# A change to a kernel

A Trainium2 kernel in raw Bass. Each change is traced through the code before it is run; then its result is given, and at the end why.

## The inputs

From the reference program:

~~~python
kernel_name = 'mk_conv_seq_d2_conv_nchw256_r2_9fb0ec'
_drawn_inputs = setup_inputs
def setup_inputs(seed: int=0):
    np.random.seed(seed)
    _w = jnp.asarray
    def _rec_inputs():
        import jax
        import jax.numpy as jnp
        _gk = jax.random.key(seed)
        x = 7.22e-05 + 1 * jax.random.normal(jax.random.fold_in(_gk, 1), (8, 128, 32, 32), jnp.float32)
        return x
    x = _rec_inputs()
    def _L0_conv_setup():
        import jax, jax.numpy as jnp
        import numpy as np
        C = 128
        C_BAR = C // 8
        key = jax.random.key(seed)
        ks = jax.random.split(key, 8)
        B, H, W = (8, 32, 32)
        s = lambda fan_in: 1.0 / np.sqrt(fan_in)
        x = jax.random.normal(ks[0], (B, C, H, W), dtype=jnp.float32)
        Wf = jax.random.normal(ks[1], (C_BAR, C), dtype=jnp.float32) * s(C)
        bf = jax.random.normal(ks[2], (C_BAR,), dtype=jnp.float32) * 0.01
        Wg = jax.random.normal(ks[3], (C_BAR, C), dtype=jnp.float32) * s(C)
        bg = jax.random.normal(ks[4], (C_BAR,), dtype=jnp.float32) * 0.01
        Wh = jax.random.normal(ks[5], (C, C), dtype=jnp.float32) * s(C)
        bh = jax.random.normal(ks[6], (C,), dtype=jnp.float32) * 0.01
        gamma = jnp.full((1,), 0.5, dtype=jnp.float32)
        return {'x': x, 'Wf': Wf, 'bf': bf, 'Wg': Wg, 'bg': bg, 'Wh': Wh, 'bh': bh, 'gamma': gamma}
    _L0_conv_all = _L0_conv_setup()
    _L0_conv_in = {k: v for k, v in _L0_conv_all.items() if k in ('Wf', 'bf', 'Wg', 'bg', 'Wh', 'bh', 'gamma')}
    del _L0_conv_all
    def _L1_conv_setup():
        import jax, jax.numpy as jnp
        import numpy as np
        NUM_GROUPS = 32
        NUM_FEATURES = 128
        EPS = 1e-05
        key = jax.random.key(seed)
        x = jax.random.normal(key, (32, NUM_FEATURES, 32, 32), dtype=jnp.float32)
        gamma = jnp.ones((NUM_FEATURES,), jnp.float32)
        beta = jnp.zeros((NUM_FEATURES,), jnp.float32)
        return {'x': x, 'gamma': gamma, 'beta': beta}
    _L1_conv_all = _L1_conv_setup()
    _L1_conv_in = {k: v for k, v in _L1_conv_all.items() if k in ('gamma', 'beta')}
    del _L1_conv_all
    return {'x': x, 'L0_conv_Wf': _L0_conv_in['Wf'], 'L0_conv_bf': _L0_conv_in['bf'], 'L0_conv_Wg': _L0_conv_in['Wg'], 'L0_conv_bg': _L0_conv_in['bg'], 'L0_conv_Wh': _L0_conv_in['Wh'], 'L0_conv_bh': _L0_conv_in['bh'], 'L0_conv_gamma': _L0_conv_in['gamma'], 'L1_conv_gamma': _L1_conv_in['gamma'], 'L1_conv_beta': _L1_conv_in['beta']}
def setup_inputs(seed=0):
    import zlib
    import numpy as np
    out = dict(_drawn_inputs(seed))
    spreads = {'L1_conv_gamma': (1.0, 0.2), 'L1_conv_beta': (0.0, 0.1)}
    factors = {'L0_conv_bf': 5.102, 'L0_conv_bg': 8.0, 'L0_conv_bh': 3.777}
    for name, (base, spread) in spreads.items():
        noise = np.random.default_rng([zlib.crc32(name.encode()), seed]).standard_normal(out[name].shape)
        drawn = base * np.exp(spread * noise) if base else spread * noise
        out[name] = jnp.asarray(drawn.astype(out[name].dtype))
    for name, factor in factors.items():
        out[name] = (out[name] * factor).astype(out[name].dtype)
    return out
~~~

## The kernel

This version passes the check below.

~~~python
from contextlib import ExitStack
import numpy as np
import concourse.bass as bass
from concourse import mybir
F32 = mybir.dt.float32
F32R = mybir.dt.float32r
BF16 = mybir.dt.bfloat16
U32 = mybir.dt.uint32
ALU = mybir.AluOpType
ACT = mybir.ActivationFunctionType
AX_X = mybir.AxisListType.X
P = 128
BANK = 512
E_SLOTS = 4
PARTNERS = 3
NORM_FLOOR = 1e-12
GN_EPS = 1e-5
WARM_UPS = 8
WFG, BFG, NMASK, GAMMA, GNG, GNB, WHT = 0, 128, 129, 130, 131, 132, 133
BH, IDENT, IOTA, WIDE = WHT + 128, WHT + 256, WHT + 384, WHT + 512
def build(nc, x, wide, out):
    B, C, N = x.shape
    T = N // P
    H = N // BANK
    KP = 4 * 16
    assert C == P and B % 2 == 0 and T % E_SLOTS == 0
    with ExitStack() as ctx:
        def sb(name, shape, dt=F32):
            return ctx.enter_context(nc.sbuf_tensor(name, shape, dt))
        def ps(name, shape):
            return ctx.enter_context(nc.psum_tensor(name, shape, F32))
        def sem(name):
            return ctx.enter_context(nc.semaphore(name))
        x_all = sb("x_all", [P, B, N])
        y_all = sb("y_all", [P, B, N])
        x_cur = sb("x_cur", [P, N])
        wd = sb("wd", [P, WIDE])
        warm = sb("warm", [P, BANK], BF16)
        fg32 = sb("fg32", [P, N])
        fg_neg = sb("fg_neg", [P, N], F32R)
        f_parts = [sb(f"f_parts{i}", [P, N], F32R) for i in range(2)]
        g_parts = [sb(f"g_parts{i}", [P, N], F32R) for i in range(2)]
        values = [sb(f"values{i}", [P, T, P]) for i in range(2)]
        probs = [sb(f"probs{i}", [P, N]) for i in range(E_SLOTS)]
        vnorm = [sb(f"vnorm{i}", [P, P]) for i in range(E_SLOTS)]
        nmax = sb("nmax", [P, T])
        rsum = sb("rsum", [P, T])
        rinv = sb("rinv", [P, T])
        squares = sb("squares", [P, N])
        y_cur = sb("y_cur", [P, N])
        yT = sb("yT", [P, T, 2 * P], F32R)
        gram_high = sb("gram_high", [P, P])
        gram_rows = sb("gram_rows", [P, P])
        sums = sb("sums", [P, H, B])
        last_sq = sb("last_sq", [P, H])
        stats = sb("stats", [P, 2 * B])
        nsq = sb("nsq", [P, B])
        rnorm = sb("rnorm", [P, B])
        mhalf = sb("mhalf", [P, B])
        cos = sb("cos", [P, P])
        half_cos = sb("half_cos", [P, P])
        half_mean = sb("half_mean", [P, P])
        nabs = sb("nabs", [P, P])
        top = sb("top", [P, 8])
        top_at = sb("top_at", [P, 8], U32)
        top_f = sb("top_f", [P, 8])
        member = [sb(f"member{i}", [P, P]) for i in range(PARTNERS)]
        memberT = sb("memberT", [P, P])
        mom = sb("mom", [P, 2 * B])
        msq = sb("msq", [P, B])
        var = sb("var", [P, B])
        inv = sb("inv", [P, B])
        scl = sb("scl", [P, B])
        msc = sb("msc", [P, B])
        shf = sb("shf", [P, B])
        s_ps = [ps(f"s_ps{i}", [P, N]) for i in range(2)]
        o_ps = ps("o_ps", [P, N])
        w_ps = ps("w_ps", [P, N])
        head_in = [sem("head_in0"), sem("head_in1")]
        x_in = [sem("x_in0"), sem("x_in1")]
        table_in = sem("table_in")
        wfg_in = sem("wfg_in")
        const_in = sem("const_in")
        cur_in = sem("cur_in")
        warm_set = sem("warm_set")
        halves_set = sem("halves_set")
        zeros_set = sem("zeros_set")
        fg_proj = sem("fg_proj")
        fg_copied = sem("fg_copied")
        neg_ready = sem("neg_ready")
        g_ready = sem("g_ready")
        f_ready = sem("f_ready")
        f_head = sem("f_head")
        v_proj = sem("v_proj")
        v_ready = sem("v_ready")
        scores = sem("scores")
        max_ready = sem("max_ready")
        exp_done = sem("exp_done")
        rinv_ready = sem("rinv_ready")
        vn_ready = sem("vn_ready")
        probs_used = sem("probs_used")
        y_ready = sem("y_ready")
        y_kept = sem("y_kept")
        sq_ready = sem("sq_ready")
        sums_ready = sem("sums_ready")
        nsq_ready = sem("nsq_ready")
        rnorm_ready = sem("rnorm_ready")
        yT_made = sem("yT_made")
        yT_high = sem("yT_high")
        yT_ready = sem("yT_ready")
        gram_made = sem("gram_made")
        gram_half = sem("gram_half")
        gram_scaled = sem("gram_scaled")
        gram_turned = sem("gram_turned")
        gram_added = sem("gram_added")
        half_turned = sem("half_turned")
        tail = sem("tail")
        member_T = sem("member_T")
        memberT_ready = sem("memberT_ready")
        mom_made = sem("mom_made")
        var_ready = sem("var_ready")
        inv_ready = sem("inv_ready")
        shift_ready = sem("shift_ready")
        v_out = sem("v_out")
        a_out = sem("a_out")
        stored = sem("stored")
        ident = wd[:, IDENT:IDENT + P]
        halves = [slice(h * BANK, (h + 1) * BANK) for h in range(H)]
        TH = T // H
        L = B - 1
        ACT_IMAGES = [b for b in range(B) if b % 3 == 2]
        VEC_IMAGES = [b for b in range(B) if b % 3 != 2]
        def image(stack, b):
            return stack[:, bass.ds(b, 1), :].rearrange("p a n -> p (a n)")
        def run_stages(engine, stage):
            stage(0, 0, first=True, previous=False, turn=False)
            stage(1, 1, turn=False)
            with engine.Fori(0, B // 2 - 2) as i:
                stage(2 * i + 2, 0, x_count=16 * i + 32)
                stage(2 * i + 3, 1, x_count=16 * i + 32)
            stage(B - 2, 0, load_ahead=False, x_count=8 * B)
            stage(B - 1, 1, project=False)
        block = ctx.enter_context(nc.Block())
        @block.sync
        def _(sp):
            def load(b, par):
                sp.dma_start(x_all[:, b, :], x[b]).then_inc(x_in[par], 16)
            def stage(b, par, first=False, previous=True, turn=True, project=True, load_ahead=True, x_count=16):
                if project:
                    sp.wait_ge(v_proj, H * (b + 1))
                    sp.wait_ge(x_in[1 - par], x_count)
                    sp.dma_start(x_cur[:, :], x_all[:, b + 1, :]).then_inc(cur_in, 16)
                    if load_ahead:
                        load(b + 2, par)
                if previous:
                    sp.wait_ge(y_ready, H * b)
                    sp.dma_start(y_all[:, b - 1, :], y_cur[:, :]).then_inc(y_kept, 16)
            for h in range(H):
                sp.dma_start(x_all[:, 0, halves[h]], x[0][:, halves[h]]).then_inc(head_in[h], 16)
            load(1, 1)
            run_stages(sp, stage)
            for n, b in enumerate(VEC_IMAGES):
                sp.wait_ge(v_out, n + 1)
                sp.dma_start(out[b], y_all[:, b, :]).then_inc(stored, 16)
            sp.wait_ge(stored, 16 * B)
        @block.gpsimd
        def _(pool):
            nc.gpsimd.memset(mhalf[:, :], -0.5).then_inc(halves_set, 1)
            pool.wait_ge(halves_set, 1)
            def parts_f(b):
                for h in range(H):
                    pool.wait_ge(neg_ready, H * b + h + 1)
                    if b >= 2:
                        pool.wait_ge(scores, T * (b - 1))
                    nc.gpsimd.tensor_tensor(f_parts[b % 2][0:KP, halves[h]], fg32[0:KP, halves[h]],
                                            fg_neg[0:KP, halves[h]].bitcast(F32), ALU.add).then_inc(f_ready, 1)
            for b in range(B):
                if b == 0:
                    parts_f(1)
                if b + 2 < B:
                    parts_f(b + 2)
                if b < L:
                    pool.wait_ge(sq_ready, b + 1)
                else:
                    pool.wait_ge(sums_ready, 1)
                nc.gpsimd.tensor_scalar(nsq[:, b:b + 1], stats[:, b + B:b + B + 1], NORM_FLOOR ** 2, None,
                                        ALU.max).then_inc(nsq_ready, 1)
                pool.wait_ge(nsq_ready, b + 1)
                nc.gpsimd.tensor_tensor(rnorm[:, b:b + 1], nsq[:, b:b + 1], mhalf[:, 0:1],
                                        ALU.pow).then_inc(rnorm_ready, 1)
            pool.wait_ge(table_in, 1)
            pool.wait_ge(var_ready, 1)
            nc.gpsimd.tensor_tensor(inv[:, :], var[:, :], mhalf[:, :], ALU.pow).then_inc(inv_ready, 1)
        @block.scalar
        def _(act):
            act.dma_start(wd[:, 0:WHT], wide[:, 0:WHT]).then_inc(wfg_in, 16)
            act.dma_start(wd[:, WHT:WIDE], wide[:, WHT:WIDE]).then_inc(const_in, 16)
            act.wait_ge(halves_set, 1)
            nc.scalar.activation(inv[:, 0:1], mhalf[:, 0:1], ACT.Exp).then_inc(table_in, 1)
            def copy_fg(b, h):
                act.wait_ge(fg_proj, H * b + h + 1)
                nc.scalar.activation(fg32[:, halves[h]], w_ps[:, halves[h]], ACT.Identity,
                                     bias=wd[:, BFG:BFG + 1]).then_inc(fg_copied, 1)
                act.wait_ge(fg_copied, H * b + h + 1)
                nc.scalar.activation(fg_neg[:, halves[h]], fg32[:, halves[h]], ACT.Copy,
                                     scale=wd[:, NMASK:NMASK + 1]).then_inc(neg_ready, 1)
            def exp(g, t, fresh=False):
                act.wait_ge(max_ready, g + 1)
                if not fresh:
                    act.wait_ge(probs_used, g + 1 - E_SLOTS)
                nc.scalar.activation(probs[t % E_SLOTS][:, :], s_ps[t % 2][:, :], ACT.Exp,
                                     bias=nmax[:, t % T:t % T + 1],
                                     accum_out=rsum[:, t % T:t % T + 1]).then_inc(exp_done, 1)
            def stage(b, par, first=False, previous=True, turn=True, project=True, load_ahead=True, x_count=16):
                for t in range(T):
                    if project or t + 2 < T:
                        exp(b * T + t + 2, t + 2, fresh=first and t + 2 < E_SLOTS)
                    if t == 0 and previous:
                        act.wait_ge(y_ready, H * b)
                        nc.scalar.activation(squares[:, :], y_cur[:, :], ACT.Square,
                                             accum_out=stats[:, bass.ds(b - 1 + B, 1)]).then_inc(sq_ready, 1)
                    if t == 1 and project:
                        act.wait_ge(g_ready, H * (b + 1))
                        if first:
                            act.wait_ge(f_head, H)
                        else:
                            act.wait_ge(f_ready, H * b)
                        copy_fg(b + 1, 0)
                    if t == 2 and project:
                        copy_fg(b + 1, 1)
                    if t == 3 and previous:
                        act.wait_ge(yT_made, b)
                        nc.scalar.activation(yT[:, :, 0:P], w_ps[:, :].rearrange("p (t c) -> p t c", c=P),
                                             ACT.Copy).then_inc(yT_high, 1)
            act.wait_ge(wfg_in, 16)
            for h in range(H):
                copy_fg(0, h)
            exp(0, 0, fresh=True)
            exp(1, 1, fresh=True)
            run_stages(act, stage)
            act.wait_ge(y_ready, H * L + 1)
            nc.scalar.activation(squares[:, halves[0]], y_all[:, L, halves[0]], ACT.Square,
                                 accum_out=last_sq[:, 0:1]).then_inc(sq_ready, 1)
            act.wait_ge(gram_made, L)
            for h in range(H):
                act.wait_ge(yT_made, L + 1 + h)
                nc.scalar.activation(yT[:, h * TH:(h + 1) * TH, 0:P],
                                     s_ps[h][:, halves[0]].rearrange("p (t c) -> p t c", c=P),
                                     ACT.Copy).then_inc(yT_high, 1)
            act.wait_ge(y_ready, H * B)
            nc.scalar.activation(squares[:, halves[1]], y_all[:, L, halves[1]], ACT.Square,
                                 accum_out=last_sq[:, 1:2]).then_inc(sq_ready, 1)
            act.wait_ge(shift_ready, 1)
            act.wait_ge(y_kept, 16 * L)
            for n, b in enumerate(ACT_IMAGES):
                nc.scalar.activation(y_all[:, b, :], y_all[:, b, :], ACT.Identity, bias=shf[:, b:b + 1],
                                     scale=scl[:, b:b + 1]).then_inc(a_out, 1)
                act.wait_ge(a_out, n + 1)
                act.dma_start(out[b], y_all[:, b, :]).then_inc(stored, 16)
        @block.vector
        def _(dve):
            def row_max(g, t):
                dve.wait_ge(scores, g + 1)
                nc.vector.reduce_max(nmax[:, t % T:t % T + 1], s_ps[t % 2][:, :], AX_X,
                                     negate=True).then_inc(max_ready, 1)
            def normalise_values(g, t, par, fresh=False):
                dve.wait_ge(exp_done, g + 1)
                nc.vector.reciprocal(rinv[:, t:t + 1], rsum[:, t:t + 1]).then_inc(rinv_ready, 1)
                dve.wait_ge(rinv_ready, g + 1)
                if not fresh:
                    dve.wait_ge(probs_used, g + 1 - E_SLOTS)
                nc.vector.tensor_scalar(vnorm[t % E_SLOTS][:, :], values[par][:, t, :], rinv[:, t:t + 1], None,
                                        ALU.mult).then_inc(vn_ready, 1)
            def parts(to, rows, columns, done):
                nc.vector.tensor_tensor(to[0:KP, columns], fg32[rows, columns], fg_neg[rows, columns].bitcast(F32),
                                        ALU.add).then_inc(done, 1)
            f_rows, g_rows = slice(0, KP), slice(KP, P)
            def add_value_bias(b, par, h, source):
                dve.wait_ge(v_proj, H * b + h + 1)
                bias = wd[:, BH:BH + P].rearrange("p (a c) -> p a c", a=1).to_broadcast([P, TH, P])
                nc.vector.tensor_tensor(values[par][:, h * TH:(h + 1) * TH, :],
                                        source[:, halves[h]].rearrange("p (t c) -> p t c", c=P),
                                        bias, ALU.add).then_inc(v_ready, 1)
            def residual(b, first):
                dve.wait_ge(probs_used, T * (b + 1))
                if not first:
                    dve.wait_ge(y_kept, 16 * b)
                    dve.wait_ge(sq_ready, b)
                    dve.wait_ge(yT_made, b)
                for h in range(H):
                    nc.vector.scalar_tensor_tensor(y_cur[:, halves[h]], o_ps[:, halves[h]], wd[:, GAMMA:GAMMA + 1],
                                                   image(x_all, b)[:, halves[h]], ALU.mult, ALU.add,
                                                   accum_out=sums[:, h, bass.ds(b, 1)]).then_inc(y_ready, 1)
            def low_part(tiles, source):
                nc.vector.tensor_tensor(yT[:, tiles, P:2 * P], source.rearrange("p (t c) -> p t c", c=P),
                                        yT[:, tiles, 0:P].bitcast(F32), ALU.subtract).then_inc(yT_ready, 1)
            def scale_gram(b, product):
                dve.wait_ge(gram_made, b + 1)
                dve.wait_ge(rnorm_ready, b + 1)
                nc.vector.tensor_scalar(gram_high[:, :], product[:, 0:P], rnorm[:, bass.ds(b, 1)], 0.5,
                                        ALU.mult, ALU.mult).then_inc(gram_half, 1)
                dve.wait_ge(gram_half, b + 1)
                nc.vector.scalar_tensor_tensor(gram_rows[:, :], product[:, P:2 * P], rnorm[:, bass.ds(b, 1)],
                                               gram_high[:, :], ALU.mult, ALU.add).then_inc(gram_scaled, 1)
            def add_gram(b, turned):
                dve.wait_ge(gram_turned, b + 1)
                dve.wait_ge(gram_added, b + 1)
                nc.vector.scalar_tensor_tensor(half_cos[:, :], turned, rnorm[:, bass.ds(b, 1)], half_cos[:, :],
                                               ALU.mult, ALU.add).then_inc(gram_added, 1)
            def stage(b, par, first=False, previous=True, turn=True, project=True, load_ahead=True, x_count=16):
                for t in range(T):
                    if t == 0 and previous:
                        residual(b - 1, first=not turn)
                    if project or t + 2 < T:
                        row_max(b * T + t + 2, t + 2)
                    if project or t + 1 < T:
                        normalise_values(b * T + t + 1, (t + 1) % T, par if t + 1 < T else 1 - par,
                                         fresh=first and t + 1 < E_SLOTS)
                    if t == 1 and turn:
                        add_gram(b - 2, w_ps[:, BANK:BANK + P])
                    if t == 0 and turn:
                        scale_gram(b - 2, w_ps)
                    if t in (2, 3) and project:
                        dve.wait_ge(neg_ready, H * (b + 1) + t - 1)
                        parts(g_parts[1 - par], g_rows, halves[t - 2], g_ready)
                    if t in (4, 5) and previous:
                        h = t - 4
                        dve.wait_ge(yT_high, b)
                        low_part(slice(h * TH, (h + 1) * TH), w_ps[:, halves[h]])
                    if t in (6, 7) and project:
                        add_value_bias(b + 1, 1 - par, t - 6, w_ps)
            nc.vector.memset(warm[:, :], 0.0).then_inc(warm_set, 1)
            for i in range(2):
                nc.vector.memset(f_parts[i][KP:P, :].bitcast(F32), 0.0).then_inc(zeros_set, 1)
                nc.vector.memset(g_parts[i][KP:P, :].bitcast(F32), 0.0).then_inc(zeros_set, 1)
            nc.vector.memset(half_cos[:, :], 0.0).then_inc(gram_added, 1)
            dve.wait_ge(wfg_in, 16)
            for h in range(H):
                dve.wait_ge(neg_ready, h + 1)
                parts(g_parts[0], g_rows, halves[h], g_ready)
                if h == 0:
                    parts(f_parts[0], f_rows, halves[0], f_head)
            parts(f_parts[0], f_rows, halves[1], f_head)
            row_max(0, 0)
            row_max(1, 1)
            dve.wait_ge(const_in, 16)
            for h in range(H):
                add_value_bias(0, 0, h, o_ps)
            normalise_values(0, 0, 0, fresh=True)
            run_stages(dve, stage)
            dve.wait_ge(probs_used, T * B)
            for h in range(H):
                nc.vector.scalar_tensor_tensor(y_all[:, L, halves[h]], o_ps[:, halves[h]], wd[:, GAMMA:GAMMA + 1],
                                               x_all[:, L, halves[h]], ALU.mult, ALU.add,
                                               accum_out=sums[:, h, L:L + 1]).then_inc(y_ready, 1)
            scale_gram(L - 1, w_ps)
            for h in range(H):
                dve.wait_ge(yT_high, L + 1 + h)
                low_part(slice(h * TH, (h + 1) * TH), s_ps[h][:, halves[0]])
            add_gram(L - 1, w_ps[:, BANK:BANK + P])
            dve.wait_ge(sq_ready, L + 2)
            nc.vector.tensor_tensor(stats[:, 2 * B - 1:2 * B], last_sq[:, 0:1], last_sq[:, 1:2],
                                    ALU.add).then_inc(sums_ready, 1)
            dve.wait_ge(y_ready, H * B)
            nc.vector.tensor_tensor(stats[:, 0:B], sums[:, 0, :], sums[:, 1, :], ALU.add).then_inc(sums_ready, 1)
            scale_gram(L, o_ps)
            add_gram(L, o_ps[:, BANK:BANK + P])
            steps = [0]
            def step(instruction):
                steps[0] += 1
                instruction.then_inc(tail, 1)
                dve.wait_ge(tail, steps[0])
            dve.wait_ge(gram_added, B + 1)
            step(nc.vector.tensor_scalar(half_mean[:, :], half_cos[:, :], 1.0 / B, None, ALU.mult))
            dve.wait_ge(half_turned, 1)
            step(nc.vector.scalar_tensor_tensor(cos[:, :], s_ps[0][:, BANK:BANK + P], 1.0 / B, half_mean[:, :],
                                                ALU.mult, ALU.add))
            step(nc.vector.scalar_tensor_tensor(nabs[:, :], cos[:, :], -1.0, cos[:, :], ALU.mult, ALU.min))
            step(nc.vector.max(top[:, :], nabs[:, :]))
            step(nc.vector.max_index(top_at[:, :], top[:, :], nabs[:, :]))
            step(nc.vector.tensor_copy(top_f[:, :], top_at[:, :]))
            for k in range(PARTNERS):
                step(nc.vector.scalar_tensor_tensor(member[k][:, :], wd[:, IOTA:IOTA + P], top_f[:, k + 1:k + 2],
                                                    ident if k == 0 else member[k - 1][:, :],
                                                    ALU.is_equal, ALU.add))
            dve.wait_ge(member_T, 1)
            nc.vector.tensor_copy(memberT[:, :], w_ps[:, 0:P]).then_inc(memberT_ready, 1)
            dve.wait_ge(mom_made, 1)
            step(nc.vector.tensor_scalar(mom[:, :], o_ps[:, 0:2 * B], 1.0 / ((PARTNERS + 1) * N), None, ALU.mult))
            step(nc.vector.tensor_tensor(msq[:, :], mom[:, 0:B], mom[:, 0:B], ALU.mult))
            nc.vector.scalar_tensor_tensor(var[:, :], mom[:, B:2 * B], GN_EPS, msq[:, :], ALU.add,
                                           ALU.subtract).then_inc(var_ready, 1)
            dve.wait_ge(inv_ready, 1)
            step(nc.vector.tensor_scalar(scl[:, :], inv[:, :], wd[:, GNG:GNG + 1], None, ALU.mult))
            step(nc.vector.tensor_tensor(msc[:, :], mom[:, 0:B], scl[:, :], ALU.mult))
            nc.vector.tensor_scalar(shf[:, :], msc[:, :], -1.0, wd[:, GNB:GNB + 1], ALU.mult,
                                    ALU.add).then_inc(shift_ready, 1)
            dve.wait_ge(shift_ready, 1)
            dve.wait_ge(y_kept, 16 * L)
            for b in VEC_IMAGES:
                nc.vector.tensor_scalar(y_all[:, b, :], y_all[:, b, :], scl[:, b:b + 1], shf[:, b:b + 1],
                                        ALU.mult, ALU.add).then_inc(v_out, 1)
        @block.tensor
        def _(pe):
            def keep_warm(to):
                for _ in range(WARM_UPS):
                    nc.tensor.matmul(to[:, halves[0]], warm[:, 0:P], warm[:, :], start=True, stop=True)
            def project_fg(b, h):
                return nc.tensor.matmul(w_ps[:, halves[h]], wd[:, WFG:WFG + P], image(x_all, b)[:, halves[h]],
                                        start=True, stop=True)
            def project_values(source, to):
                for t in range(T):
                    last = nc.tensor.matmul(to[:, t * P:(t + 1) * P], source[:, t * P:(t + 1) * P],
                                            wd[:, WHT:WHT + P], start=True, stop=True)
                    if t % TH == TH - 1:
                        last.then_inc(v_proj, 1)
            def score(t, par):
                for h in halves:
                    last = nc.tensor.matmul(s_ps[t % 2][:, h], f_parts[par][:, t * P:(t + 1) * P],
                                            g_parts[par][:, h], start=True, stop=True)
                last.then_inc(scores, 1)
            def attend(g, t, after=None):
                pe.wait_ge(vn_ready, g + 1)
                for h in range(H):
                    if after is not None:
                        pe.wait_ge(y_ready, H * (after - 1) + h + 1)
                    last = nc.tensor.matmul(o_ps[:, halves[h]], vnorm[t % E_SLOTS][:, :],
                                            probs[t % E_SLOTS][:, halves[h]],
                                            start=(t == 0), stop=(t == T - 1))
                last.then_inc(probs_used, 1)
            def transposes(source, to, tiles, first=0):
                for t in tiles:
                    last = nc.tensor.transpose(to[:, (t - first) * P:(t - first + 1) * P], source[:, t * P:(t + 1) * P], ident)
                last.then_inc(yT_made, 1)
            def gram(to, tiles):
                for t in tiles:
                    last = nc.tensor.matmul(to[:, 0:2 * P], yT[:, t, 0:P], yT[:, t, :], start=(t == 0),
                                            stop=(t == T - 1))
                return last
            def turn_gram(b, to):
                pe.wait_ge(gram_scaled, b + 1)
                nc.tensor.transpose(to, gram_rows[:, :], ident).then_inc(gram_turned, 1)
            def stage(b, par, first=False, previous=True, turn=True, project=True, load_ahead=True, x_count=16):
                for t in range(T):
                    if project or t + 2 < T:
                        pe.wait_ge(exp_done, b * T + t + 1)
                        if t + 2 == T:
                            pe.wait_ge(g_ready, H * (b + 2))
                            pe.wait_ge(f_ready, H * b + 1)
                        if t == 2:
                            if first:
                                pe.wait_ge(f_head, H)
                            else:
                                pe.wait_ge(f_ready, H * b)
                        score((t + 2) % T, par if t + 2 < T else 1 - par)
                    if first and t == 0:
                        keep_warm(w_ps)
                    if t == 1 and turn:
                        turn_gram(b - 2, w_ps[:, BANK:BANK + P])
                    attend(b * T + t, t, b if t == 0 and previous else None)
                    if t == 1 and project:
                        if first:
                            pe.wait_ge(fg_copied, H)
                        pe.wait_ge(x_in[1 - par], x_count)
                        for h in range(H):
                            if h == 1 and turn:
                                pe.wait_ge(gram_added, b)
                            project_fg(b + 1, h).then_inc(fg_proj, 1)
                    if t == 3 and previous:
                        if project:
                            pe.wait_ge(fg_copied, H * (b + 2))
                        else:
                            pe.wait_ge(gram_added, b)
                        transposes(y_cur, w_ps, range(T))
                    if t == 5 and project:
                        if previous:
                            pe.wait_ge(yT_ready, H * b)
                        else:
                            pe.wait_ge(fg_copied, 2 * H)
                        pe.wait_ge(cur_in, 16 * (b + 1))
                        project_values(x_cur, w_ps)
                if previous:
                    if project:
                        pe.wait_ge(v_ready, H * (b + 2))
                    pe.wait_ge(yT_ready, H * b)
                    gram(w_ps, range(T)).then_inc(gram_made, 1)
            pe.wait_ge(warm_set, 1)
            keep_warm(o_ps)
            pe.wait_ge(wfg_in, 16)
            for h in range(H):
                pe.wait_ge(head_in[h], 16)
                project_fg(0, h).then_inc(fg_proj, 1)
            pe.wait_ge(const_in, 16)
            project_values(x_all[:, 0, :], o_ps)
            pe.wait_ge(zeros_set, 4)
            pe.wait_ge(g_ready, H)
            pe.wait_ge(f_head, 1)
            score(0, 0)
            score(1, 0)
            keep_warm(w_ps)
            run_stages(pe, stage)
            for h in range(H):
                pe.wait_ge(y_ready, H * L + 1 + h)
                transposes(y_all[:, L, :], s_ps[h], range(h * TH, (h + 1) * TH), first=h * TH)
                if h == 0:
                    turn_gram(L - 1, w_ps[:, BANK:BANK + P])
            for h in range(H):
                pe.wait_ge(yT_ready, H * L + 1 + h)
                last = gram(o_ps, range(h * TH, (h + 1) * TH))
            last.then_inc(gram_made, 1)
            turn_gram(L, o_ps[:, BANK:BANK + P])
            pe.wait_ge(gram_added, B + 1)
            nc.tensor.transpose(s_ps[0][:, BANK:BANK + P], half_cos[:, :], ident).then_inc(half_turned, 1)
            pe.wait_ge(tail, 6 + PARTNERS)
            nc.tensor.transpose(w_ps[:, 0:P], member[PARTNERS - 1][:, :], ident).then_inc(member_T, 1)
            pe.wait_ge(memberT_ready, 1)
            pe.wait_ge(sums_ready, 2)
            nc.tensor.matmul(o_ps[:, 0:2 * B], memberT[:, :], stats[:, :], start=True, stop=True).then_inc(mom_made, 1)
def kernel(x, L0_conv_Wf, L0_conv_bf, L0_conv_Wg, L0_conv_bg, L0_conv_Wh, L0_conv_bh, L0_conv_gamma,
           L1_conv_gamma, L1_conv_beta):
    import concourse.bacc as bacc
    from concourse.bass_utils import run_bass_kernel_spmd
    f32 = np.float32
    a = {k: np.asarray(v) for k, v in locals().items() if k.startswith(("x", "L"))}
    B, C, Hh, Ww = a["x"].shape
    CB = a["L0_conv_Wf"].shape[0]
    wide = np.zeros((P, WIDE), f32)
    wide[:, WFG:WFG + P] = np.concatenate([a["L0_conv_Wf"].T] * 4 + [a["L0_conv_Wg"].T] * 4, axis=1)
    wide[:, WHT:WHT + P] = a["L0_conv_Wh"].T
    wide[:, BH:BH + P] = a["L0_conv_bh"][None, :]
    wide[:, IDENT:IDENT + P] = np.eye(P, dtype=f32)
    wide[:, IOTA:IOTA + P] = np.arange(P, dtype=f32)[None, :]
    wide[:, BFG] = np.concatenate([a["L0_conv_bf"]] * 4 + [a["L0_conv_bg"]] * 4)
    low = np.repeat(np.array([0, 1, 0, 1, 0, 0, 1, 1], f32), CB)
    wide[:, NMASK] = np.where(low > 0, f32(-1), f32(0))
    wide[:, GAMMA] = a["L0_conv_gamma"][0]
    wide[:, GNG] = a["L1_conv_gamma"]
    wide[:, GNB] = a["L1_conv_beta"]
    arrays = {"x_dram": np.ascontiguousarray(a["x"].reshape(B, C, Hh * Ww)), "wide_dram": wide}
    nc = bacc.Bacc("TRN2", target_bir_lowering=False, num_devices=1)
    args = [nc.dram_tensor(k, v.shape, F32, kind="ExternalInput").ap() for k, v in arrays.items()]
    args.append(nc.dram_tensor("out_dram", (B, C, Hh * Ww), F32, kind="ExternalOutput").ap())
    build(nc, *args)
    r = run_bass_kernel_spmd(nc, [arrays], core_ids=[0])
    return r.results[0]["out_dram"].reshape(B, C, Hh, Ww)
~~~

## The check

Each version is built for the chip and then run in the instruction-level simulator with its race detector on. The run must end, and the outputs must be finite and agree with the reference within bounds. A version can fail by a data race, a semaphore race, a deadlock, NaN or inf, wrong values, a read of memory that it has not written, or a refusal by the build. The simulator fills memory that was never written with NaN and refuses most reads of bytes that still belong to an earlier tile. The race detector takes semaphore waits and drains, with what follows from them, as order. Queue order serves between TensorE's matmuls and transposes, except in the row-tile case below; on another engine it does not order a compute instruction's write after an earlier compute instruction's read, whatever the distance. It also counts as data races, when nothing orders them, two engines on one PSUM bank and 32-partition quadrant, reads included; two matmuls from different row tiles of one tiling mode into one bank and quadrant; and two Pool instructions in which different Q7 cores both read or both write the same 16 partitions, the cores being counted from each operand's start partition. A wait on an engine's compute instruction covers its earlier compute instructions. Most reads of SBUF or PSUM bytes last written under another tensor's name are refused, padding included.

## Change 1, to the kernel above

~~~diff
--- before.py
+++ after.py
@@ -316,7 +316,7 @@
                     if project or t + 1 < T:
                         normalise_values(b * T + t + 1, (t + 1) % T, par if t + 1 < T else 1 - par,
                                          fresh=first and t + 1 < E_SLOTS)
-                    if t == 1 and turn:
+                    if t == 2 and turn:
                         add_gram(b - 2, w_ps[:, BANK:BANK + P])
                     if t == 0 and turn:
                         scale_gram(b - 2, w_ps)
@@ -408,12 +408,11 @@
             def project_fg(b, h):
                 return nc.tensor.matmul(w_ps[:, halves[h]], wd[:, WFG:WFG + P], image(x_all, b)[:, halves[h]],
                                         start=True, stop=True)
-            def project_values(source, to):
-                for t in range(T):
+            def project_values(source, to, h):
+                for t in range(h * TH, (h + 1) * TH):
                     last = nc.tensor.matmul(to[:, t * P:(t + 1) * P], source[:, t * P:(t + 1) * P],
                                             wd[:, WHT:WHT + P], start=True, stop=True)
-                    if t % TH == TH - 1:
-                        last.then_inc(v_proj, 1)
+                last.then_inc(v_proj, 1)
             def score(t, par):
                 for h in halves:
                     last = nc.tensor.matmul(s_ps[t % 2][:, h], f_parts[par][:, t * P:(t + 1) * P],
@@ -455,9 +454,9 @@
                         score((t + 2) % T, par if t + 2 < T else 1 - par)
                     if first and t == 0:
                         keep_warm(w_ps)
+                    attend(b * T + t, t, b if t == 0 and previous else None)
                     if t == 1 and turn:
                         turn_gram(b - 2, w_ps[:, BANK:BANK + P])
-                    attend(b * T + t, t, b if t == 0 and previous else None)
                     if t == 1 and project:
                         if first:
                             pe.wait_ge(fg_copied, H)
@@ -473,15 +472,16 @@
                             pe.wait_ge(gram_added, b)
                         transposes(y_cur, w_ps, range(T))
                     if t == 5 and project:
-                        if previous:
-                            pe.wait_ge(yT_ready, H * b)
-                        else:
-                            pe.wait_ge(fg_copied, 2 * H)
                         pe.wait_ge(cur_in, 16 * (b + 1))
-                        project_values(x_cur, w_ps)
+                        for h in range(H):
+                            if previous:
+                                pe.wait_ge(yT_ready, H * (b - 1) + h + 1)
+                            else:
+                                pe.wait_ge(fg_copied, 2 * H)
+                            project_values(x_cur, w_ps, h)
                 if previous:
                     if project:
-                        pe.wait_ge(v_ready, H * (b + 2))
+                        pe.wait_ge(v_ready, H * (b + 1) + 1)
                     pe.wait_ge(yT_ready, H * b)
                     gram(w_ps, range(T)).then_inc(gram_made, 1)
             pe.wait_ge(warm_set, 1)
@@ -491,7 +491,8 @@
                 pe.wait_ge(head_in[h], 16)
                 project_fg(0, h).then_inc(fg_proj, 1)
             pe.wait_ge(const_in, 16)
-            project_values(x_all[:, 0, :], o_ps)
+            for h in range(H):
+                project_values(x_all[:, 0, :], o_ps, h)
             pe.wait_ge(zeros_set, 4)
             pe.wait_ge(g_ready, H)
             pe.wait_ge(f_head, 1)
~~~

### Trace

**Step 1. The hunks.**
- DVE `stage`: `add_gram(b - 2, w_ps[:, BANK:BANK + P])` moves from `t == 1` to `t == 2`. It reads w_ps bank 1, waits on `gram_turned` and `gram_added`, and increments `gram_added`.
- PE `project_values` takes `h`, issues four matmuls per call and increments `v_proj` once.
- PE `stage`: `turn_gram` at t = 1 goes behind `attend` (w_ps bank 1, `gram_scaled`, `gram_turned`).
- PE `stage` t = 5: the `cur_in` wait comes first, then each half waits `yT_ready, H * (b - 1) + h + 1` or `fg_copied, 2 * H`.
- PE stage end: the `v_ready` wait drops from H*(b+2) to H*(b+1)+1 before `gram(w_ps, ...)`.
- PE prologue: two calls of `project_values(..., o_ps, h)`.

The constants are N = 1024, T = 8, H = 2, TH = 4, B = 8. w_ps spans two banks: columns 0:512 in bank 0 and 512:1024 in bank 1.

**Step 2. Counts of `v_proj`.** Each call covers t = 0..3 or 4..7, and its last matmul increments once. The prologue makes 2 and each projecting stage 2 more, as before. SP's `v_proj, H * (b + 1)` before refilling `x_cur` therefore still means that both halves of the earlier projection are complete. DVE's `v_proj, H * b + h + 1` still names the matching half.

**Step 3. Does half 0 of the projection overwrite `yT` source data?** Stage 1: half 0 waits `yT_ready` ≥ 1, half 1 waits ≥ 2. The first increment is `low_part` over `w_ps[:, halves[0]]`, bank 0. The ACT copy of all of w_ps precedes it, since DVE waits `yT_high, b` first. Half 0 writes only bank 0 while DVE may read bank 1. Different banks do not collide by the Trainium skill's "PSUM — Partial Sum Buffer" page. A middle stage, b = 4, waits 7 and then 8, with the same pairing. In stage 0 both halves wait `fg_copied` ≥ 4, which covers both ACT reads of w_ps.

**Step 4. Does the weaker `v_ready` wait expose a bank?** `gram` writes columns 0:256, bank 0. At stage 1 the wait is 5: two for image 0, two for image 1, one for half 0 of image 2. That half was read from bank 0, so its read is finished. The half still being read is in bank 1, which `gram` does not touch. The next bank 1 writer in stage 2 is `turn_gram(0)`, behind `gram_scaled` ≥ 1. That increment comes from DVE after its stage 1 `add_value_bias` calls, and a wait on an engine's compute instruction covers its earlier compute instructions. At stage 7 there is no projection, so no `v_ready` wait is made. Closed.

**Step 5. `turn_gram` behind `attend`.** At stage 2, t = 1, `attend(17, 1)` waits `vn_ready` ≥ 18. DVE supplies this with `normalise_values(17, ...)` at its t = 0, before `scale_gram(0)`. That call needs `exp_done` ≥ 18 and `probs_used` ≥ 14, both reachable. `turn_gram(0)` then waits `gram_scaled` ≥ 1, given by DVE at t = 0 after `gram_made` ≥ 1 and `rnorm_ready` ≥ 1. This move alone holds nothing up.

**Step 6. Who releases `project_fg(b + 1, 1)`?** PE at t = 1 runs:
`if h == 1 and turn: pe.wait_ge(gram_added, b)`.
The memset of `half_cos` gives 1. Stages 0 and 1 have turn=False, so nothing more is added before stage 2. The first Fori trip (i = 0) calls `stage(2, 0, ...)` with turn=True, and PE needs `gram_added` ≥ 2. Only `add_gram(0)` supplies it, and that call is now in DVE's t = 2.

**Step 7. Can DVE reach that call?** DVE's order at t = 2 of stage 2 is `row_max(20, 4)`, `normalise_values(19, 3, ...)`, then `add_gram(0)`. The first begins with `dve.wait_ge(scores, g + 1)`, so `scores` ≥ 21.

PE's count of scores:
- The prologue issues scores 0 and 1, count 2.
- Stage 0 adds 8, count 10; stage 1 adds 8, count 18.
- Stage 2, t = 0: score 18, count 19.
- Stage 2, t = 1: score 19, count 20.
- Stage 2, t = 2: score 20, count 21.

The t = 1 iteration holds the wait of step 6, behind score 19 and in front of the t = 2 iteration. When PE stops there, `scores` can be at most 20.

**Step 8. The cycle.** PE waits for `gram_added` = 2, which DVE gives after `row_max(20, 4)`. DVE waits for `scores` = 21, which PE gives after `project_fg(3, 1)`. Each engine waits in its own stream, and neither can pass its wait. No other engine increments `scores` or `gram_added`. Before the change `add_gram` was in DVE's t = 1, behind `row_max(19, 3)` needing only 20, which PE had already issued. The move by one t turns a satisfiable wait into a closed cycle.

**Step 9. Other engines at that moment.** ACT waits at t = 2 for `max_ready` ≥ 21, or earlier in `copy_fg(3, 1)` for `fg_proj`; both depend on the stopped pair. Pool waits for `neg_ready` of a later half, and SP for later counts. None can free PE or DVE. The dependence has nothing to do with timing.

**Step 10. Could something fail earlier?** Stages 0 and 1 skip the moved gram calls and are covered for the split by steps 2 to 4. No new name or unwritten byte is read, operands are unchanged in kind, and no storage is added. The waits are spread over two engines inside loops, and no printed line shows a builder check that would refuse them. Even if the build found the cycle, the class would be the same.

**Step 11. Weighing.** The per-half projection and the lower `v_ready` count look ordered by bank. The moved `add_gram` gives a circular wait that is certain on every schedule, first met in stage 2. The run is expected to stop there with PE at `gram_added` ≥ 2 and DVE at `scores` ≥ 21.

Verdict before the run: it deadlocks (chance of passing: 2 in 100).

### Result

The version deadlocked.

~~~text
DeadlockException: Deadlock detected!
simulate(): machine quiescent with 7 timeline(s) still parked — deadlock:
  Core 0: DVE waits for PE, PE waits for DVE.
  The program has branches, so an instruction said to be still to come may never run.
  Core 0: DVE is stuck at I-813 (TensorReduce, kernel.py:264): scores (Sem119) is 20 and must be >= 21. PE I-1464 (Matmult, kernel.py:418) adds 1 on each pass of its loop, and PE is stuck in that loop at I-1964; 29 more instructions would add to it.
  Core 0: PE is stuck at I-1964 (FusedRegOps, just before kernel.py:409): gram_added (Sem138) is 1 and must be >= 2. DVE I-821 (TensorScalarPtr, kernel.py:308) would add 1, but comes 5 instructions after I-813, where DVE is stuck; 5 more instructions would add to it.
  Core 0: ACT is stuck at I-381 (RegisterAlu, just before kernel.py:211): max_ready (Sem120) is 20 and must be >= 21. DVE I-780 (TensorReduce, kernel.py:264) adds 1 on each pass of its loop, and DVE is stuck in that loop at I-813; 29 more instructions would add to it.
  Core 0: SP is stuck at I-119 (EventSemaphore, just before kernel.py:152): v_proj (Sem117) is 6 and must be >= 8. PE I-1565 (Matmult, kernel.py:413) would add 1, but comes 37 instructions after I-1964, where PE is stuck; 5 more instructions would add to it.
  Core 0: PL is stuck at I-186 (EventSemaphore, just before kernel.py:175): neg_ready (Sem113) is 7 and must be >= 8. ACT I-376 (Activation, kernel.py:205) adds 1 on each pass of its loop, and ACT is stuck in that loop at I-381; 5 more instructions would add to it.
~~~

## Trying a fix

Steps 6 to 8 found this fault: DVE is held in `row_max(20, 4)` with `scores` 20 of 21, while PE is held at `gram_added` 1 of 2 before `project_fg(3, 1)`. The line `if t == 2 and turn:` closes the cycle, so only that line is restored.

~~~diff
--- before.py
+++ after.py
@@ -317,5 +317,5 @@
                         normalise_values(b * T + t + 1, (t + 1) % T, par if t + 1 < T else 1 - par,
                                          fresh=first and t + 1 < E_SLOTS)
-                    if t == 2 and turn:
+                    if t == 1 and turn:
                         add_gram(b - 2, w_ps[:, BANK:BANK + P])
                     if t == 0 and turn:
~~~

DVE reaches `add_gram(0)` after `scores` 20 and `vn_ready` 19. PE's `attend(17, 1)` needs only `vn_ready` 18, so `turn_gram(0)` behind it still runs. The split projection and lower `v_ready` count, now first reached in the loop, are the remaining risk. Their halves lie in separate banks, and `gram_scaled` covers the bank 1 read before `turn_gram` writes. Both look ordered, so a pass is likely. Chance of passing: 94 in 100.

The patched version passed the check.

The run confirms that the restored line cures the deadlock and that the retained lines pass together; no hunk was tested alone, and no chip ran it. It gives up the later `add_gram`. Moving half 1 of `project_fg` and its wait behind PE's next score may also do. The forecast's "now first reached in the loop" is false for both: the prologue and stages 0 and 1 already run the split projection, and stage 1 already waits on the lower `v_ready` count, all before the loop.

## Why change 1 failed

Each engine runs its stream in order and cannot pass an unmet wait; this comes from the code and the message. Before the change, everything in front of DVE's `add_gram` could be met by work that PE issues before its own wait on `gram_added`. A chip would hang too: the Trainium skill's page "Debugging Trainium Hangs" lists unsatisfiable semaphore waits as a usual cause (not run).

The trace in hindsight. The trace's forecast was right, and by the true cause, which steps 6 to 8 decided.

Step 9 is false in "or earlier in `copy_fg(3, 1)`". In ACT's `stage` at t = 2, `exp(20, 4)` comes first and `copy_fg(b + 1, 1)` after it, so that call is later. The message has ACT waiting on `max_ready`. The cycle does not rest on it.

The result settles step 10's doubt about the build: the program was built and the simulator stopped it. The per-half waits and the lower `v_ready` count of steps 3 and 4 stay in the patched version, which passed, as does the `turn_gram` order of step 5.

To carry over. When a call that increments a semaphore moves to a later place on one engine, list the waits it now stands behind, and check that nothing those waits need, directly or through a third engine, comes only after the wait for its increment.
